# A change to a kernel

A Trainium2 kernel in raw Bass. Each change is traced through the code before it is run; then its result is given, and at the end why.

## The inputs

From the reference program:

~~~python
kernel_name = 'mk_decoder_postln_d1_seqx_r4_3bb6c2'
~~~

The reference program's inputs, by name, type and shape:

~~~text
x: float32 [8, 112, 256]
ctx_1024: float32 [8, 375, 256]
mask_Bx1xSxS2_ik1: int32 [8, 1, 112, 375]
L0_attn_Wq: float32 [256, 256]
L0_attn_bq: float32 [256]
L0_attn_Wk: float32 [2, 256, 256]
L0_attn_bk: float32 [2, 256]
L0_attn_Wv: float32 [2, 256, 256]
L0_attn_bv: float32 [2, 256]
L0_attn_Wo: float32 [256, 256]
L0_attn_bo: float32 [256]
L0_attn_ln_g: float32 [256]
L0_attn_ln_b: float32 [256]
L0_xattn_wq: float32 [256, 256]
L0_xattn_wk: float32 [256, 256]
L0_xattn_wv: float32 [256, 256]
L0_xattn_wo: float32 [256, 256]
L0_xattn_bq: float32 [256]
L0_xattn_bk: float32 [256]
L0_xattn_bv: float32 [256]
L0_xattn_bo: float32 [256]
L0_ffn_gate_w: float32 [8, 256]
L0_ffn_expert_bias: float32 [8]
L0_ffn_w_up: float32 [8, 352, 256]
L0_ffn_w_down: float32 [8, 256, 352]
L0_ffn_shared_w_up: float32 [352, 256]
L0_ffn_shared_w_down: float32 [256, 352]
~~~

## The kernel

This version passes the check below. Parts that the changes do not touch are left out, as marked.

~~~python
from contextlib import ExitStack
import numpy as np
import concourse.bass as bass
from concourse import mybir
F32 = mybir.dt.float32
BF16 = mybir.dt.bfloat16
F32R = mybir.dt.float32r
I32 = mybir.dt.int32
U32 = mybir.dt.uint32
ALU = mybir.AluOpType
ACT = mybir.ActivationFunctionType
AX = mybir.AxisListType
B, S, C = 8, 112, 256
T = 375
H, D = 16, 16
E, HID = 8, 352
P = 128
CT = C // P
KT, KP = 3, T // 3
TP = T + 1
HPT = P // D
HG = 4
NG = H // HG
UNITS = NG * KT
HT = 3
HLAST = HID - (HT - 1) * P
HIDP = HT * P
UP = 4
NUP = E * HT // UP
NPROJ = 5 * C
NQK = 3 * C
QKH = NQK // D
EPS = 1e-5
SHIFT = -20.0
MASKED = -1e30
NEWTON = 3
NSTEPS = 4 * NEWTON + 2
NROUTE, NSPLIT = 7, 4
MAGIC = float(0x5F3759DF)
C_ID, C_BLK, C_HM, C_TRI, C_END = 0, P, 2 * P, 2 * P + HPT, 2 * P + HPT + E * E
def program(nc, x_rows, x_cols, ctx_cols, mask_cols, consts, expert_pick, w_proj, b_proj, w_out1, b_out1, ln_g, ln_b,
            w_x, b_q2, b_k2, b_v2, b_out2, gate_w, expert_bias, w_up, w_down, sh_up, sh_down, out):
    with ExitStack() as ctx:
        def sb(name, shape, dt=F32):
            return ctx.enter_context(nc.sbuf_tensor(name, shape, dt))
        def two(name, shape, dt=F32):
            return [sb(f"{name}{n}", shape, dt) for n in range(2)]
        def bank(name):
            return ctx.enter_context(nc.psum_tensor(name, [P, 512], F32))
        def sem(name):
            return ctx.enter_context(nc.semaphore(name))
        def sems(name, n):
            return [sem(f"{name}{k}") for k in range(n)]
# ... lines 54 to 88 left out
        one_col = sb("one_col", [P, 1])
# ... lines 90 to 104 left out
        ysq = th
        ss = sb("ss", [S, QKH])
        ri = sb("ri", [S, QKH], U32)
        rr = [sb(f"rr{n}", [S, QKH]) for n in range(NEWTON)]
# ... lines 109 to 145 left out
        x2 = sb("x2", [S, C])
# ... lines 147 to 167 left out
        z3 = x2
        yo = two("yo", [S, C])
        pa0, pa1, pb, pv, pc, pd = bank("pa0"), bank("pa1"), bank("pb"), bank("pv"), bank("pc"), bank("pd")
# ... lines 171 to 183 left out
        a_tanh, a_y, a_sq, a_ss = sem("a_tanh"), sem("a_y"), sem("a_sq"), sem("a_ss")
        a_newton = sem("a_newton")
# ... lines 186 to 190 left out
        n_z, n_stat, n_rs, n_x = sems("n_z", 3), sems("n_stat", 3), sems("n_rs", 3), sems("n_x", 3)
# ... lines 192 to 194 left out
        k_mm, k_hi, k_lo, v_mm, v_out = (
            sems("k_mm", CT), sems("k_hi", CT), sems("k_lo", CT), sems("v_mm", 2), sems("v_out", 2))
# ... lines 197 to 201 left out
        c_x2T, c_x2Tc, c_gate, c_tanh = sem("c_x2T"), sem("c_x2Tc"), sem("c_gate"), sem("c_tanh")
# ... lines 203 to 206 left out
        c_sup, c_srelu, c_ssq, c_down = sem("c_sup"), sem("c_srelu"), sem("c_ssq"), sem("c_down")
        def turns(n, k, ring=2):
            return UNITS // ring * (n - 1) + k // ring + 1
        def bodies(eng, body):
            for i in range(-1, 2):
                body(i // 2, i % 2, True, i >= 0, i >= 1, False, i)
            with eng.Fori(1, B // 2 - 1) as j:
                for off in range(2):
                    body(j, off, True, True, True, True, 2 + off)
            for i in range(B - 2, B + 2):
                body(i // 2, i % 2, i + 1 < B, i < B, i - 1 < B, True, i)
        def tiled(ap, n):
            return ap.rearrange("p (t s) -> p t s", t=n)
        block = ctx.enter_context(nc.Block())
        @block.sync
        def _(sp):
            def rows(ap, n):
                return ap.rearrange("(a n) -> a n", a=1).broadcast_to([S, n])
            def tiles(ap):
                return ap.rearrange("(t p) n -> p t n", p=P)
            def load(batch, p):
                sp.dma_start(xc[p], x_cols[batch]).then_inc(in_x[p], 16)
                sp.dma_start(xr[p][:, :], x_rows[batch]).then_inc(in_x[p], 16)
                sp.dma_start(cc[p][:, :, 0:T], ctx_cols[batch]).then_inc(in_c[p], 16)
                sp.dma_start(mraw[p][:, :, :], mask_cols[batch]).then_inc(in_c[p], 16)
            sp.dma_start(cst[:, :], consts).then_inc(l_const, 16)
            for k in range(3):
                lo, hi = 2 * C * k, min(2 * C * k + 2 * C, NPROJ)
                sp.dma_start(wp[:, :, lo:hi], tiles(w_proj)[:, :, lo:hi]).then_inc(l_proj[k], 16)
                if k == 0:
                    sp.dma_start(xc[0], x_cols[0]).then_inc(in_x[0], 16)
                    sp.dma_start(xr[0][:, :], x_rows[0]).then_inc(in_x[0], 16)
                    sp.dma_start(bp[:, :], rows(b_proj, NPROJ)).then_inc(l_bias, 16)
            sp.dma_start(cc[0][:, :, 0:T], ctx_cols[0]).then_inc(in_c[0], 16)
            sp.dma_start(mraw[0][:, :, :], mask_cols[0]).then_inc(in_c[0], 16)
            sp.dma_start(wkv, w_x[1:3].rearrange("w (t p) n -> p w t n", p=P)).then_inc(l_x, 16)
            for m, w in enumerate((0, 3)):
                sp.dma_start(wqo[:, m, :, :], tiles(w_x[w])).then_inc(l_x, 16)
            sp.dma_start(bq2[:, :], b_q2).then_inc(l_x, 16)
            sp.dma_start(bk2[:, :], b_k2).then_inc(l_x, 16)
            sp.dma_start(lng[:, :], ln_g).then_inc(l_out, 16)
            sp.dma_start(lnb[:, :], ln_b).then_inc(l_out, 16)
            sp.dma_start(bv2[:, :], b_v2).then_inc(l_out, 16)
            sp.dma_start(wo1[:, :, :], tiles(w_out1)).then_inc(l_out, 16)
            sp.dma_start(bo1[:, :], rows(b_out1, C)).then_inc(l_out, 16)
            sp.dma_start(bo2[:, :], rows(b_out2, C)).then_inc(l_out, 16)
            load(1, 1)
            sp.dma_start(gw[:, :, :], tiles(gate_w)).then_inc(l_shared, 16)
            sp.dma_start(eb[:, :], rows(expert_bias, E)).then_inc(l_shared, 16)
            sp.dma_start(pick[:, :, :], expert_pick).then_inc(l_shared, 16)
            sp.dma_start(su[:, :, 0:HID], tiles(sh_up)).then_inc(l_shared, 16)
            sp.dma_start(sd[:, :, :], tiles(sh_down[0:(HT - 1) * P, :])).then_inc(l_shared, 16)
            sp.dma_start(sdl[:, :], sh_down[(HT - 1) * P:HID, :]).then_inc(l_shared, 16)
            def body(j, off, has_f, has_a, has_b, has_c, i):
                p = off
                n = 2 * j + off
                if 1 <= i < B - 1:
                    q = 1 - p
                    sp.wait_ge(a_xh, n)
                    sp.wait_ge(a_xl, n)
                    sp.wait_ge(a_xb, n)
                    sp.wait_ge(a_ch, n)
                    sp.wait_ge(a_cl, n)
                    sp.wait_ge(a_mneg, n)
                    load(n + 1, q)
                if has_c:
                    sp.wait_ge(n_x[2], n - 1)
                    sp.dma_start(out[n - 2], yo[p][:, :]).then_inc(stored[p], 16)
            bodies(sp, body)
            for p in range(2):
                sp.wait_ge(stored[p], 16 * (B // 2 + 1))
        @block.gpsimd
        def _(pool):
            nc.gpsimd.memset(one_col[:], 1.0).then_inc(c_pool, 1)
            nc.gpsimd.memset(shift_col[:], SHIFT).then_inc(c_pool, 1)
            nc.gpsimd.memset(neg_half[:], -0.5).then_inc(c_pool, 1)
# ... lines 283 to 286 left out
            def expert_up():
                for k in range(3):
                    pool.wait_ge(c_wh[k], 1)
                    pool.wait_ge(c_wl[k], 1)
                for t in range(CT):
                    pool.dma_start(wu[:, t, :, 0:HID], w_up.rearrange("e (t p) n -> t p e n", p=P)[t]).then_inc(l_moe, 16)
                nc.gpsimd.memset(wu[:, :, :, HID:HIDP], 0.0).then_inc(c_pad, 1)
                nc.gpsimd.memset(su[:, :, HID:HIDP], 0.0).then_inc(c_pad, 1)
            def expert_down():
                pool.wait_ge(c_kvh, 1)
                pool.wait_ge(c_kvl, 1)
                for t in range(HT - 1):
                    pool.dma_start(wd[:, t, :, :], w_down[:, t * P:(t + 1) * P, :].rearrange("e p n -> p e n")).then_inc(
                        l_moe, 16)
                pool.dma_start(wdl[:, :, :], w_down[:, (HT - 1) * P:HID, :].rearrange("e p n -> p e n")).then_inc(l_moe, 16)
            def rstd(s_in, s_out, ve, rs, n):
                pool.wait_ge(s_in, 3 * n)
                nc.gpsimd.tensor_tensor(rs[:, :], ve[:, :], neg_half[0:S, :], ALU.pow).then_inc(s_out, 1)
            def body(j, off, has_f, has_a, has_b, has_c, i):
                p, q = off, 1 - off
                n = 2 * j + off
                if i == -1:
                    pool.wait_ge(c_pool, 3)
                for w in range(NEWTON):
                    if has_a:
                        root = rr[w + 1] if w < NEWTON - 1 else ra
                        pool.wait_ge(a_newton, NSTEPS * n + 4 * w + 2)
                        nc.gpsimd.tensor_tensor(ra[:, :], rr[w][:, :], rr[w][:, :], ALU.mult).then_inc(a_newton, 1)
                        pool.wait_ge(a_newton, NSTEPS * n + 4 * w + 3)
                        nc.gpsimd.tensor_tensor(rb[:, :], ra[:, :], ss[:, :], ALU.mult).then_inc(a_newton, 1)
                        pool.wait_ge(a_newton, NSTEPS * n + 4 * w + 4)
                        pool.nop(nofuse=True)
                        nc.gpsimd.tensor_scalar(rb[:, :], rb[:, :], -0.5, 1.5, ALU.mult, ALU.add).then_inc(a_newton, 1)
                        pool.wait_ge(a_newton, NSTEPS * n + 4 * w + 5)
                        nc.gpsimd.tensor_tensor(root[:, :], rb[:, :], rr[w][:, :], ALU.mult).then_inc(a_newton, 1)
                if has_c:
                    rstd(n_stat[1], n_rs[1], ve_x[1], rs_x[1], n - 1)
                if has_b:
                    if has_c:
                        pool.wait_ge(n_x[1], n - 1)
                    pool.wait_ge(n_x[0], n)
                    if i == 1:
                        pool.wait_ge(n_z[2], 1)
                    nc.gpsimd.tensor_tensor(xb2[:, :], x1[q][:, :], bias2[:, :], ALU.add).then_inc(b_xb, 1)
                if has_f and i >= 0:
                    pool.wait_ge(a_xh, n + 2)
# ... lines 333 to 346 left out
                if has_a:
# ... lines 348 to 351 left out
                    else:
                        pool.wait_ge(n_x[0], n)
                    nc.gpsimd.tensor_tensor(xb1[:, :], xr[p][:, :], bias1[:, :], ALU.add).then_inc(a_xb, 1)
                if has_c:
                    pool.wait_ge(c_srelu, n - 1)
                    nc.gpsimd.tensor_tensor(hs2[:, :, :], hsr[:, :, :], hsr[:, :, :], ALU.mult).then_inc(c_ssq, 1)
                if has_f:
                    pool.wait_ge(a_ch, n + 2)
                    if i >= 0:
                        pool.wait_ge(v_mm[1], n + 1)
                    nc.gpsimd.tensor_tensor(ccl[:, :, :], cc[q], cch[:, :, :].bitcast(F32),
                                            ALU.subtract).then_inc(a_cl, 1)
                if has_a:
                    rstd(n_stat[0], n_rs[0], ve_x[0], rs_x[0], n + 1)
                if has_c:
                    for u in range(NUP - 1):
                        pool.wait_ge(c_relu[u % 2], NUP // 2 * (n - 2) + u // 2 + 1)
                        nc.gpsimd.tensor_tensor(h2[u][:, :, :], hr[u % 2][:, :, :], hr[u % 2][:, :, :],
                                                ALU.mult).then_inc(c_sq[u % 2], 1)
                if has_a:
                    pool.wait_ge(a_qh, n + 1)
                    if has_b:
                        pool.wait_ge(b_score[(UNITS - 1) % 2], turns(n, UNITS - 1))
                    nc.gpsimd.tensor_tensor(
                        qzh[:, 1, :, :], qh[:, 1, :].bitcast(F32).unsqueeze(1).broadcast_to([P, HPT, S]),
                        head_mask.unsqueeze(2).broadcast_to([P, HPT, S]), ALU.mult)
                if has_c:
                    rstd(n_stat[2], n_rs[2], ve_x[2], rs_x[2], n - 1)
# ... lines 380 to 383 left out
                if has_a:
                    pool.wait_ge(a_ql, n + 1)
                    nc.gpsimd.tensor_tensor(
                        qzl[:, 1, :, :], ql[:, 1, :].unsqueeze(1).broadcast_to([P, HPT, S]),
                        head_mask.unsqueeze(2).broadcast_to([P, HPT, S]), ALU.mult).then_inc(a_qz[1], 1)
            bodies(pool, body)
        @block.scalar
        def _(act):
            def narrow(dst, src, s_out):
                nc.scalar.copy(dst, src).then_inc(s_out, 1)
            for k in range(3):
                lo, hi = 2 * C * k, min(2 * C * k + 2 * C, NPROJ)
                act.wait_ge(c_wid[k], CT)
                narrow(wph[:, :, lo:hi], wp[:, :, lo:hi], c_wh[k])
                if k == 0:
                    act.wait_ge(in_x[0], 32)
                    narrow(xch[:, :, :], xc[0], a_xh)
            act.wait_ge(l_x, 80)
            narrow(wkvh[:, :, :, :], wkv, c_kvh)
            act.wait_ge(c_pool, 3)
            def body(j, off, has_f, has_a, has_b, has_c, i):
                p, q = off, 1 - off
                n = 2 * j + off
                def relu(u):
                    act.wait_ge(c_up[u % 2], NUP // 2 * (n - 2) + u // 2 + 1)
                    if u >= 2:
                        act.wait_ge(c_sq[u % 2], NUP // 2 * (n - 2) + u // 2)
                    nc.scalar.activation(hr[u % 2][:, :, :], tiled((pc, pb)[u % 2][:, 0:UP * S], UP),
                                         ACT.Relu).then_inc(c_relu[u % 2], 1)
                for k in range(UNITS):
                    if k == 0:
                        if has_c:
                            act.wait_ge(b_pv[(UNITS - 1) % 3], UNITS // 3 * (n - 1))
                            nc.scalar.copy(oT[:, :, :], tiled(pv[:, 0:NG * S], NG)).then_inc(b_oT, 1)
                    if has_a and k == 0:
                        act.wait_ge(a_y, n + 1)
                        nc.scalar.activation(ysq[:, :], y[:, :], ACT.Square, bias=one_col[0:S, :]).then_inc(a_sq, 1)
                    if has_a and k in (1, 2):
                        h = k - 1
                        act.wait_ge(k_mm[h], n + 1)
                        nc.scalar.activation(kTh[p][:, h, :], (pa1, pc)[h][:, 0:TP], ACT.Identity,
                                             bias=bk2[:, h:h + 1]).then_inc(k_hi[h], 1)
                    if has_c and k == 1:
                        act.wait_ge(b_obT, n - 1)
                        nc.scalar.copy(obT[:, :, :], tiled(pd[:, 0:CT * S], CT)).then_inc(b_obTc, 1)
                    if has_a and k == 3:
                        act.wait_ge(v_mm[0], n + 1)
                        nc.scalar.copy(va[p][:, 0:2, :, 0:D],
                                       pb[0:KP, :].rearrange("p (t h d) -> p t h d", t=2, d=D)).then_inc(v_out[0], 1)
                    if has_c and k == 6:
                        act.wait_ge(c_sT, n - 1)
                        nc.scalar.copy(sT[:, :], pc[0:3 * E, 0:S // 2].bitcast(BF16)).then_inc(c_sTc, 1)
                    if has_c and k == 4:
                        act.wait_ge(c_x2T, n - 1)
                        nc.scalar.copy(x2T[:, :, :], tiled(pc[:, 0:CT * S], CT)).then_inc(c_x2Tc, 1)
                    if has_a and k == 4:
                        act.wait_ge(a_qT, n + 1)
                        nc.scalar.copy(qT1[:, :, :], tiled(pa0[:, 0:CT * S], CT)).then_inc(a_qTc, 1)
                    if has_b:
                        act.wait_ge(b_clip[k % 2], turns(n, k))
                        if k >= 3:
# ... lines 445 to 447 left out
                        nc.scalar.activation(pe_[k % 3][:, :, :], uc[k % 2][:, :, :], ACT.Exp,
                                             bias=shift_col[0:KP, :]).then_inc(b_exp[k % 2], 1)
                    if has_a and k == 4:
                        act.wait_ge(v_mm[1], n + 1)
                        nc.scalar.copy(va[p][:, 2, :, 0:D],
                                       pb[0:KP, 0:C].rearrange("p (h d) -> p h d", d=D)).then_inc(v_out[1], 1)
                    if has_f and k == 7:
                        if i == -1:
                            act.wait_ge(c_ctxpad, 2)
                        else:
                            act.wait_ge(v_mm[1], n + 1)
                        act.wait_ge(in_c[q], 32 * (j + off + 1))
                        narrow(cch[:, :, :], cc[q], a_ch)
                    if has_c and k == 4:
                        act.wait_ge(c_gate, n - 1)
                        nc.scalar.activation(gt[:, :], pc[0:S, 0:E], ACT.Tanh, scale=0.5).then_inc(c_tanh, 1)
                    if has_f and i >= 0 and k == 4:
                        act.wait_ge(in_x[q], 32 * (j + off + 1))
                        act.wait_ge(a_proj[2], n + 1)
                        narrow(xch[:, :, :], xc[q], a_xh)
                    if has_c and k == 5:
                        act.wait_ge(c_sup, n - 1)
                        nc.scalar.activation(hsr[:, :, :], tiled(pc[:, 0:HT * S], HT), ACT.Relu).then_inc(c_srelu, 1)
                    if has_a and k == 6:
                        act.wait_ge(a_onT, n + 1)
                        nc.scalar.copy(onT[:, :, :], tiled(pa1[:, 0:CT * S], CT)).then_inc(a_onTc, 1)
                    if has_a and k == 9:
                        act.wait_ge(a_x1T, n + 1)
                        nc.scalar.copy(x1T[:, :, :], tiled(pa1[:, 0:CT * S], CT)).then_inc(a_x1Tc, 1)
                    if has_c and 8 <= k < 11:
                        relu(2 * (k - 8))
                        relu(2 * (k - 8) + 1)
                        if k == 10:
                            act.wait_ge(c_relu[1], NUP // 2 * (n - 1))
                            nc.scalar.activation(h2[NUP - 1][:, :, :], hr[1][:, :, :], ACT.Square).then_inc(c_sq[1], 1)
                    if has_a and k == 9:
                        act.wait_ge(a_qs, n + 1)
                        if has_b:
                            act.wait_ge(a_qz[1], n)
                        narrow(qh[:, :, :], qs[:, :, :], a_qh)
                    if has_f and k == 9:
                        act.wait_ge(a_z[1], n + 2)
                        nc.scalar.activation(th[:, :], z[:, 0:NQK], ACT.Tanh, scale=0.5).then_inc(a_tanh, 1)
            bodies(act, body)
        @block.vector
        def _(dve):
            dve.wait_ge(l_const, 16)
            for k in range(3):
                lo, hi = 2 * C * k, min(2 * C * k + 2 * C, NPROJ)
                dve.wait_ge(l_proj[k], 16)
                for t in range(CT):
                    diag = wp[:, t, lo:hi].rearrange("p (m c) -> p m c", c=C)[:, :, t * P:(t + 1) * P]
                    nc.vector.tensor_tensor(diag, diag, ident.unsqueeze(1).broadcast_to([P, (hi - lo) // C, P]),
                                            ALU.add).then_inc(c_wid[k], 1)
                if k == 0:
                    dve.wait_ge(a_xh, 1)
                    nc.vector.tensor_tensor(xcl[:, :, :], xc[0], xch[:, :, :].bitcast(F32),
                                            ALU.subtract).then_inc(a_xl, 1)
                dve.wait_ge(c_wh[k], 1)
                nc.vector.tensor_tensor(wpl[:, :, lo:hi], wp[:, :, lo:hi], wph[:, :, lo:hi].bitcast(F32),
                                        ALU.subtract).then_inc(c_wl[k], 1)
            def prepare():
                dve.wait_ge(l_out, 96)
                for t in range(CT):
                    nc.vector.tensor_scalar(wo1g[:, t, :], wo1[:, t, :], lng[:, t:t + 1], None, ALU.mult).then_inc(
                        c_wo, 1)
                for m, col in enumerate((lnb, bv2)):
                    nc.vector.tensor_copy(rep[:, m, :, :], col[:, :].unsqueeze(2).broadcast_to([P, CT, S])).then_inc(
                        c_rep, 1)
                nc.vector.tensor_copy(identb[:, :], ident).then_inc(c_id, 1)
                for p in range(2):
                    nc.vector.memset(yo[p][:, :], 0.0).then_inc(stored[p], 16)
            def statistics(m, src, n):
                dve.wait_ge(n_z[m], n + (m == 2))
                nc.vector.bn_stats(st_x[m][:, :], src[:, :]).then_inc(n_stat[m], 1)
                dve.wait_ge(n_stat[m], 3 * (n - 1) + 1)
                dve.nop(nofuse=True)
                nc.vector.bn_aggr(mv_x[m][:, :], st_x[m][:, :]).then_inc(n_stat[m], 1)
                dve.wait_ge(n_stat[m], 3 * (n - 1) + 2)
                nc.vector.tensor_scalar(ve_x[m][:, :], mv_x[m][:, 1:2], EPS, None, ALU.add).then_inc(n_stat[m], 1)
            def normalise(m, dst, src, n):
                dve.wait_ge(n_rs[m], n)
                nc.vector.tensor_scalar(dst[:, :], src[:, :], mv_x[m][:, 0:1], rs_x[m][:, 0:1], ALU.subtract,
                                        ALU.mult).then_inc(n_x[m], 1)
            def heads(ap):
                return ap.rearrange("p (h d) -> p h d", d=D)
            def over_d(ap):
                return ap.unsqueeze(2).broadcast_to([S, QKH, D])
            def body(j, off, has_f, has_a, has_b, has_c, i):
                p, q = off, 1 - off
                n = 2 * j + off
                def shifted(k):
                    lo, hi = 2 * C * k, min(2 * C * k + 2 * C, NPROJ)
                    dve.wait_ge(a_proj[k], n + 1 if k == 2 else n + 2)
                    if i == -1:
                        dve.wait_ge(l_bias, 16)
                    elif k == 0:
                        dve.wait_ge(a_states, n + 1)
                    nc.vector.tensor_tensor(z[:, lo:hi], (pa1, pa1, pa0)[k][0:S, 0:hi - lo], bp[:, lo:hi],
                                            ALU.add).then_inc(a_z[k], 1)
                for k in range(UNITS):
                    if has_b:
# ... lines 550 to 557 left out
                            out=uc[k % 2][:, :, :], in0=tiled(ps[k % 2][0:KP, 0:HG * S], HG),
                            scalar=-100.0, in1=mk[q][:, k % KT, :].unsqueeze(1).broadcast_to([KP, HG, S]),
                            op0=ALU.max, op1=ALU.min).then_inc(b_clip[k % 2], 1)
                    if has_c and k == 0:
                        dve.wait_ge(b_otr, n - 1)
                        packed = pd[0:S, :].rearrange("p (h d) -> p h d", d=2 * D)
                        nc.vector.reciprocal(rec[:, :], packed[:, :, D:D + 1].rearrange("p h a -> p (h a)")).then_inc(
                            b_rec, 1)
                        dve.wait_ge(b_rec, n - 1)
                        nc.vector.tensor_tensor(heads(ob[:, :]), packed[:, :, 0:D],
                                                rec[:, :].unsqueeze(2).broadcast_to([S, H, D]), ALU.mult).then_inc(
                                                    b_o, 1)
                    if has_f and k == 8:
                        shifted(1)
                    if i == -1 and k == 8:
                        dve.wait_ge(c_kvh, 1)
                        nc.vector.tensor_tensor(wkvl[:, :, :, :], wkv, wkvh[:, :, :, :].bitcast(F32),
                                                ALU.subtract).then_inc(c_kvl, 1)
                    if has_a and k == 9:
                        dve.wait_ge(in_c[p], 32 * (j + 1))
                        nc.vector.tensor_scalar(mk[p][:, :, :], mraw[p][:, :, :], 0.0, MASKED, ALU.is_equal,
                                                ALU.mult).then_inc(a_mneg, 1)
                        dve.wait_ge(a_mneg, n + 1)
                        nc.vector.tensor_scalar(mk[p][:, :, :], mk[p][:, :, :], 100.0, None, ALU.add).then_inc(a_mk, 1)
                    if has_a and k == 0:
                        dve.wait_ge(a_sq, n + 1)
                        nc.vector.tensor_reduce(ss[:, :], heads(ysq[:, :]), AX.X, ALU.add).then_inc(a_ss, 1)
                        dve.wait_ge(a_ss, n + 1)
                        nc.vector.tensor_scalar(ri[:, :], ss[:, :].bitcast(U32), 1, None,
                                                ALU.logical_shift_right).then_inc(a_newton, 1)
                        dve.wait_ge(a_newton, NSTEPS * n + 1)
                        nc.vector.tensor_scalar(rr[0][:, :].bitcast(U32), ri[:, :], -1.0, MAGIC, ALU.mult,
                                                ALU.add).then_inc(a_newton, 1)
                    if has_a and k == 1:
                        shifted(2)
                    if has_c and k == 2:
                        dve.wait_ge(b_wo, n - 1)
                        dve.wait_ge(b_xb, n - 1)
                        nc.vector.tensor_tensor(z2[:, :], pd[0:S, 0:C], xb2[:, :], ALU.add).then_inc(n_z[1], 1)
                        statistics(1, z2, n - 1)
                    if has_a and k in (1, 2):
                        h = k - 1
                        dve.wait_ge(k_hi[h], n + 1)
                        nc.vector.scalar_tensor_tensor(
                            out=kTl[p][:, h, :], in0=(pa1, pc)[h][:, 0:TP], scalar=bk2[:, h:h + 1],
                            in1=kTh[p][:, h, :].bitcast(F32), op0=ALU.add, op1=ALU.subtract).then_inc(k_lo[h], 1)
                    if i == 0 and k == 2:
                        prepare()
                    if has_c and k == 3:
                        normalise(1, x2, z2, n - 1)
                    if has_a and k == 2:
                        dve.wait_ge(a_newton, NSTEPS * (n + 1))
                        nc.vector.tensor_tensor(nrm[:, :], ra[:, :], ss[:, :], ALU.mult).then_inc(a_nrm, 1)
                        dve.wait_ge(a_nrm, n + 1)
                        nc.vector.tensor_scalar(rb[:, :], nrm[:, :], 2e-6, None, ALU.add).then_inc(a_nrme, 1)
                        dve.wait_ge(a_nrme, n + 1)
                        nc.vector.reciprocal(rn[:, :], rb[:, :]).then_inc(a_rn, 1)
                        dve.wait_ge(a_rn, n + 1)
                        nc.vector.scalar_tensor_tensor(out=heads(yn[:, :]), in0=heads(y[:, :]), scalar=1.0,
                                                       in1=over_d(rn[:, :]), op0=ALU.add,
                                                       op1=ALU.mult).then_inc(a_yn, 1)
                    if has_a and k == 4:
                        dve.wait_ge(a_states, n + 1)
                        if i >= 1:
                            dve.wait_ge(a_out, n)
                        nc.vector.scalar_tensor_tensor(
                            out=st0[:, :, :], in0=tiled(pa1[:, 0:CT * P], CT),
                            scalar=1.0 / (S * S), in1=block_mask.unsqueeze(1).broadcast_to([P, CT, P]),
                            op0=ALU.mult, op1=ALU.mult).then_inc(a_st0, 1)
                        dve.wait_ge(a_st0, n + 1)
                        nc.vector.tensor_tensor(st[:, :, :], tiled(pa1[:, CT * P:2 * CT * P], CT),
                                                st0[:, :, :], ALU.mult).then_inc(a_st, 1)
                    if has_c and k == 4:
                        dve.wait_ge(c_tanh, n - 1)
                        nc.vector.tensor_scalar(sc[:, :], gt[:, :], 0.5, 0.5, ALU.mult, ALU.add).then_inc(
                            c_route, 1)
                        dve.wait_ge(c_route, NROUTE * (n - 2) + 1)
                        nc.vector.tensor_tensor(bs[:, :], sc[:, :], eb[:, :], ALU.add).then_inc(c_route, 1)
                        dve.wait_ge(c_route, NROUTE * (n - 2) + 2)
                        mine = bs[:, :].unsqueeze(2).broadcast_to([S, E, E])
# ... lines 638 to 640 left out
                        dve.wait_ge(c_route, NROUTE * (n - 2) + 4)
                        nc.vector.tensor_tensor(cmp[:, :, 1, :], eqs[:, :, :], lower, ALU.mult).then_inc(c_route, 1)
                        dve.wait_ge(c_route, NROUTE * (n - 2) + 5)
                        nc.vector.tensor_reduce(rank[:, :], cmp[:, :, :, :].rearrange("p e a f -> p e (a f)"), AX.X,
                                                ALU.add).then_inc(c_route, 1)
                        dve.wait_ge(c_route, NROUTE * (n - 2) + 6)
                        nc.vector.scalar_tensor_tensor(out=ssel[:, :], in0=rank[:, :], scalar=1.5, in1=sc[:, :],
                                                       op0=ALU.is_lt, op1=ALU.mult).then_inc(c_route, 1)
                    if has_a and k == 5:
                        dve.wait_ge(a_out, n + 1)
# ... lines 651 to 654 left out
                        dve.wait_ge(a_stat, 3 * n + 2)
                        nc.vector.tensor_scalar(ve_a[:, :], mv_a[:, 1:2], EPS, None, ALU.add).then_inc(a_stat, 1)
                    if has_f and k == 5:
                        shifted(0)
                    if has_a and k == 5:
                        dve.wait_ge(a_rs, n + 1)
                        nc.vector.tensor_scalar(on[:, :], pa0[0:S, 0:C], mv_a[:, 0:1], rs_a[:, 0:1], ALU.subtract,
                                                ALU.mult).then_inc(a_on, 1)
                    if i == 0 and k == 6:
                        dve.wait_ge(c_bias_mm, 1)
                        nc.vector.tensor_tensor(bias1[:, :], pd[0:S, 0:C], bo1[:, :], ALU.add).then_inc(c_bias, 1)
                        nc.vector.tensor_tensor(bias2[:, :], pd[0:S, C:2 * C], bo2[:, :], ALU.add).then_inc(n_z[2], 1)
                    if has_a and not has_c and k == 7:
                        dve.wait_ge(a_wo, n + 1)
                        dve.wait_ge(a_xb, n + 1)
                        nc.vector.tensor_tensor(z1[:, :], pa0[0:S, 0:C], xb1[:, :], ALU.add).then_inc(n_z[0], 1)
                        statistics(0, z1, n + 1)
                        normalise(0, x1[p], z1, n + 1)
                    if has_c and k == 7:
                        for g in range(2):
                            dve.wait_ge(c_bc[g], n - 1)
                            for t in range(CT):
                                last = nc.vector.tensor_tensor(
                                    xs[:, t, 4 * g:4 * g + 4, :], tiled((pc, pb)[g][:, 0:4 * S], 4),
                                    x2T[:, t, :].unsqueeze(1).broadcast_to([P, 4, S]), ALU.mult)
                            last.then_inc(c_xs[g], 1)
                            if has_a and g == 0:
                                dve.wait_ge(a_wo, n + 1)
                                dve.wait_ge(a_xb, n + 1)
                                nc.vector.tensor_tensor(z1[:, :], pa0[0:S, 0:C], xb1[:, :], ALU.add).then_inc(n_z[0], 1)
                                statistics(0, z1, n + 1)
                    if has_a and has_c and k == 7:
                        normalise(0, x1[p], z1, n + 1)
                    if has_a and k == 9:
                        dve.wait_ge(a_q2, n + 1)
                        if has_b:
                            dve.wait_ge(a_qz[1], n)
                        for t in range(CT):
                            last = nc.vector.tensor_scalar(qs[:, t, :], pa0[:, t * S:(t + 1) * S], bq2[:, t:t + 1], 0.25,
                                                           ALU.add, ALU.mult)
                        last.then_inc(a_qs, 1)
                    if has_a and k == 10:
                        spread = head_mask.unsqueeze(2).broadcast_to([P, HPT, S])
                        dve.wait_ge(a_qh, n + 1)
                        nc.vector.tensor_tensor(ql[:, :, :], qs[:, :, :], qh[:, :, :].bitcast(F32),
                                                ALU.subtract).then_inc(a_ql, 1)
                        nc.vector.tensor_tensor(
                            qzh[:, 0, :, :], qh[:, 0, :].bitcast(F32).unsqueeze(1).broadcast_to([P, HPT, S]), spread,
                            ALU.mult)
                        dve.wait_ge(a_ql, n + 1)
                        nc.vector.tensor_tensor(
                            qzl[:, 0, :, :], ql[:, 0, :].unsqueeze(1).broadcast_to([P, HPT, S]), spread,
                            ALU.mult).then_inc(a_qz[0], 1)
                if has_c:
                    dve.wait_ge(c_down, n - 1)
                    nc.vector.tensor_tensor(z3[:, :], pd[0:S, 0:C], x2[:, :], ALU.add).then_inc(n_z[2], 1)
                    statistics(2, z3, n - 1)
                if has_f:
                    dve.wait_ge(a_tanh, n + 2)
                    if i >= 0:
                        dve.wait_ge(a_states, n + 1)
                    nc.vector.scalar_tensor_tensor(out=y[:, :], in0=th[:, :], scalar=1.0, in1=z[:, 0:NQK],
                                                   op0=ALU.add, op1=ALU.mult).then_inc(a_y, 1)
                if has_c:
                    dve.wait_ge(stored[p], 16 * j)
                    normalise(2, yo[p], z3, n - 1)
            bodies(dve, body)
        @block.tensor
        def _(pe):
            pe.wait_ge(l_const, 16)
            pe.wait_ge(c_va, 2)
            def product(dst, lhs, rhs):
                for t in range(CT):
                    last = nc.tensor.matmul(dst, lhs(t), rhs(t), start=(t == 0), stop=(t == CT - 1))
                return last
            def product3(dst, lhs, lhs_low, rhs, rhs_low):
                for t in range(CT):
                    nc.tensor.matmul(dst, lhs(t), rhs(t), start=(t == 0), stop=False)
                    nc.tensor.matmul(dst, lhs(t), rhs_low(t), start=False, stop=False)
                    last = nc.tensor.matmul(dst, lhs_low(t), rhs(t), start=False, stop=(t == CT - 1))
                return last
            def turn(dst, src):
                for t in range(CT):
                    last = nc.tensor.transpose(dst[:, t * S:(t + 1) * S], src[:, t * P:(t + 1) * P], ident[0:S, 0:S])
                return last
            def biases():
                pe.wait_ge(l_out, 96)
                pe.wait_ge(c_rep, 2)
                for m in range(2):
                    for t in range(CT):
                        last = nc.tensor.matmul(pd[0:S, m * C:(m + 1) * C], rep[:, m, t, :],
                                                wo1[:, t, :] if m == 0 else wqo[:, 1, t, :], start=(t == 0),
                                                stop=(t == CT - 1))
                last.then_inc(c_bias_mm, 1)
            def body(j, off, has_f, has_a, has_b, has_c, i):
                p, q = off, 1 - off
                n = 2 * j + off
                def score(k):
                    g, kt = divmod(k, KT)
                    t, h0 = divmod(g * HG, HPT)
                    if k == 0:
                        pe.wait_ge(a_qz[0], n)
                        pe.wait_ge(k_lo[1], n)
                    if g * HG == HPT and kt == 0:
                        pe.wait_ge(a_qz[1], n)
# ... lines 760 to 769 left out
                def weigh(k):
                    g, kt = divmod(k, KT)
                    pe.wait_ge(b_exp[k % 2], turns(n, k))
                    if k == 0:
                        pe.wait_ge(v_out[1], n)
                    if k == 0 and i >= 2:
                        pe.wait_ge(b_oT, n - 1)
                    for h in range(HG):
                        last = nc.tensor.matmul(pv[2 * D * h:2 * D * (h + 1), g * S:(g + 1) * S],
                                                va[q][:, kt, g * HG + h, :], pe_[k % 3][:, h, :],
                                                start=(kt == 0), stop=(kt == KT - 1))
                    last.then_inc(b_pv[k % 3], 1)
                def up(u):
                    if u < 2:
                        pe.wait_ge(c_xs[u], n - 1)
                    else:
                        pe.wait_ge(c_relu[u % 2], NUP // 2 * (n - 2) + u // 2)
                    for m in range(UP):
                        e, ht = divmod(u * UP + m, HT)
                        last = product((pc, pb)[u % 2][:, m * S:(m + 1) * S],
                                       lambda t: wu[:, t, e, ht * P:(ht + 1) * P], lambda t: xs[:, t, e, :])
                    last.then_inc(c_up[u % 2], 1)
                def down(u):
                    pe.wait_ge(c_sq[u % 2], NUP // 2 * (n - 2) + u // 2 + 1)
                    for m in range(UP):
                        e, ht = divmod(u * UP + m, HT)
                        lhs, rhs = h2[u][:, m, :], wd[:, ht % 2, e, :]
                        if ht == HT - 1:
                            lhs, rhs = h2[u][0:HLAST, m, :], wdl[:, e, :]
                        last = nc.tensor.matmul(pd[0:S, 0:C], lhs, rhs, start=False, stop=(u == NUP - 1 and m == UP - 1))
                    if u == NUP - 1:
                        last.then_inc(c_down, 1)
                def project(k):
                    lo, hi = 2 * C * k, min(2 * C * k + 2 * C, NPROJ)
                    if k == 0:
                        pe.wait_ge(a_xl, n + 2)
                    if k == 1 and i == -1:
                        pe.wait_ge(a_z[0], 1)
                    if i == (0 if k == 2 else -1):
                        pe.wait_ge(c_wl[k], 1)
                    elif k == 2:
                        pe.wait_ge(a_qs, n)
                    product3((pa1, pa1, pa0)[k][0:S, 0:hi - lo], lambda t: xch[:, t, :], lambda t: xcl[:, t, :],
                             lambda t: wph[:, t, lo:hi], lambda t: wpl[:, t, lo:hi]).then_inc(a_proj[k], 1)
                def keys(h):
                    if h == 0:
                        pe.wait_ge(a_cl, n + 1)
                        if i == 0:
                            pe.wait_ge(c_kvl, 1)
                        if i == 0:
                            pe.wait_ge(a_z[1], 1)
                    product3((pa1, pc)[h][:, 0:TP], lambda t: wkvh[:, 0, t, h * P:(h + 1) * P],
                             lambda t: wkvl[:, 0, t, h * P:(h + 1) * P], lambda t: cch[:, t, :],
                             lambda t: ccl[:, t, :]).then_inc(k_mm[h], 1)
                def values(kts):
                    for m, kt in enumerate(kts):
                        last = product3(pb[0:KP, m * C:(m + 1) * C], lambda t: cch[:, t, kt * KP:(kt + 1) * KP],
                                        lambda t: ccl[:, t, kt * KP:(kt + 1) * KP], lambda t: wkvh[:, 1, t, :],
                                        lambda t: wkvl[:, 1, t, :])
                    return last
                for k in range(UNITS):
                    if has_b:
                        score(k)
                    if k == 0 and has_c:
                        pe.wait_ge(b_oT, n - 1)
                        pe.wait_ge(n_z[2], n - 1)
                        for g in range(NG):
                            last = nc.tensor.transpose(pd[0:S, g * P:(g + 1) * P], oT[:, g, :], ident)
                        last.then_inc(b_otr, 1)
                    if k == 0 and has_a:
                        project(2)
                    if k in (1, 2) and has_a:
                        keys(k - 1)
                    if k == 1 and has_c:
                        pe.wait_ge(b_o, n - 1)
                        turn(pd, ob).then_inc(b_obT, 1)
                    if has_b and k >= 2:
                        weigh(k - 2)
                    if k == 2:
                        if has_c:
                            pe.wait_ge(b_obTc, n - 1)
                            product(pd[0:S, 0:C], lambda t: obT[:, t, :], lambda t: wqo[:, 1, t, :]).then_inc(b_wo, 1)
                    if k == 3:
                        if has_a:
                            if i >= 1:
                                pe.wait_ge(v_out[1], n)
                            values((0, 1)).then_inc(v_mm[0], 1)
                    if k == 4:
                        if has_a:
                            pe.wait_ge(a_yn, n + 1)
                            pe.wait_ge(a_z[2], n + 1)
                            pe.wait_ge(k_lo[0], n + 1)
                            turn(pa0, yn).then_inc(a_qT, 1)
                            for m in range(2):
                                for t in range(CT):
                                    last = nc.tensor.matmul(
                                        pa1[:, (m * CT + t) * P:(m * CT + t + 1) * P],
                                        yn[:, C * (m + 1) + t * P:C * (m + 1) + (t + 1) * P],
                                        z[:, NQK + m * C + t * P:NQK + m * C + (t + 1) * P], start=True, stop=True)
                            last.then_inc(a_states, 1)
                        if has_c:
                            pe.wait_ge(n_x[1], n - 1)
                            if has_a:
                                pe.wait_ge(k_lo[1], n + 1)
                            turn(pc, x2).then_inc(c_x2T, 1)
                        if has_a:
                            pe.wait_ge(v_out[0], n + 1)
                            values((2,)).then_inc(v_mm[1], 1)
                        if has_c:
                            if i == 2:
                                pe.wait_ge(l_shared, 96)
                                pe.wait_ge(c_pad, 2)
                                pe.wait_ge(c_id, 1)
                            pe.wait_ge(c_x2Tc, n - 1)
                            product(pc[0:S, 0:E], lambda t: x2T[:, t, :], lambda t: gw[:, t, :]).then_inc(c_gate, 1)
                        if has_a:
                            pe.wait_ge(a_st, n + 1)
                            pe.wait_ge(a_qTc, n + 1)
                            for t in range(CT):
                                last = nc.tensor.matmul(pa0[0:S, t * P:(t + 1) * P], qT1[:, t, :], st[:, t, :],
                                                        start=True, stop=True)
                            last.then_inc(a_out, 1)
                    if k == 5:
                        if has_c:
                            pe.wait_ge(c_tanh, n - 1)
                            for ht in range(HT):
                                last = product(pc[:, ht * S:(ht + 1) * S], lambda t: su[:, t, ht * P:(ht + 1) * P],
                                               lambda t: x2T[:, t, :])
                            last.then_inc(c_sup, 1)
                    if has_f and k == 5:
                        project(0)
                    if k == 6:
                        if has_c:
                            pe.wait_ge(c_split, NSPLIT * (n - 1))
                            pe.wait_ge(c_srelu, n - 1)
                            nc.tensor.transpose(pc[0:3 * E, 0:S // 2].bitcast(BF16),
                                                s3[:, :, :].rearrange("p a e -> p (a e)"),
                                                identb[0:S, 0:S]).then_inc(c_sT, 1)
                        if has_a:
                            pe.wait_ge(a_on, n + 1)
                            if has_f:
                                pe.wait_ge(a_z[0], n + 2)
                            turn(pa1, on).then_inc(a_onT, 1)
                        if i == 0:
                            biases()
                    if k == 7:
                        if has_c:
                            pe.wait_ge(c_sTc, n - 1)
                            if has_a:
                                pe.wait_ge(v_out[1], n + 1)
                            for g in range(2):
                                for e in range(4):
                                    last = nc.tensor.matmul((pc, pb)[g][:, e * S:(e + 1) * S], pick[:, 4 * g + e, :],
                                                            sT[:, :], start=True, stop=True)
                                last.then_inc(c_bc[g], 1)
                        if has_c:
                            pe.wait_ge(c_ssq, n - 1)
                            for ht in range(HT):
                                lhs, rhs = hs2[:, ht, :], sd[:, ht % 2, :]
                                if ht == HT - 1:
                                    lhs, rhs = hs2[0:HLAST, ht, :], sdl[:, :]
                                nc.tensor.matmul(pd[0:S, 0:C], lhs, rhs, start=(ht == 0), stop=False)
                    if k == 7:
                        if has_a:
# ... lines 934 to 936 left out
                            product(pa0[0:S, 0:C], lambda t: onT[:, t, :], lambda t: wo1g[:, t, :]).then_inc(a_wo, 1)
                    if has_f and k == 7:
                        project(1)
                    if has_a and k == 9:
                        pe.wait_ge(n_x[0], n + 1)
                        if has_f:
                            pe.wait_ge(a_z[1], n + 2)
                        turn(pa1, x1[p]).then_inc(a_x1T, 1)
                    if has_c and 8 <= k < 11:
                        if k == 8 and i == 2:
# ... lines 947 to 967 left out
def _consts():
    i = np.arange(P)
    c = np.zeros((P, C_END), np.float32)
    c[:, C_ID:C_ID + P] = i[:, None] == i[None, :]
    c[:, C_BLK:C_BLK + P] = (i[:, None] // D) == (i[None, :] // D)
    c[:, C_HM:C_HM + HPT] = (i[:, None] // D) == np.arange(HPT)[None, :]
    e = np.arange(E)
    c[:, C_TRI:C_TRI + E * E] = (e[None, :] < e[:, None]).reshape(1, E * E)
    return c
def kernel(**inputs):
# ... lines 978 to 981 left out
    def cols(v):
        v = np.swapaxes(v, -1, -2)
        return np.moveaxis(v.reshape(v.shape[:-2] + (CT, P, v.shape[-1])), -3, -2)
    def col(v):
        return v.reshape(CT, P).T
# ... lines 987 to 1019 left out
    for name, v in arrays.items():
        v = np.ascontiguousarray(v)
        feeds[f"in_{name}"] = v
        args.append(nc.dram_tensor(f"in_{name}", v.shape, mybir.dt.from_np(v.dtype), kind="ExternalInput").ap())
    args.append(nc.dram_tensor("out_0", (B, S, C), F32, kind="ExternalOutput").ap())
# ... lines 1025 to 1028 left out
~~~

## The check

Each version is built for the chip and then run in the instruction-level simulator with its race detector on. The run must end, and the outputs must be finite and agree with the reference within bounds. A version can fail by a data race, a semaphore race, a deadlock, NaN or inf, wrong values, a read of memory that it has not written, or a refusal by the build. The simulator fills memory that was never written with NaN and refuses most reads of bytes that still belong to an earlier tile.

## Change 1, to the kernel above

~~~diff
--- before.py
+++ after.py
@@ -415,9 +415,6 @@
                         if has_c:
                             act.wait_ge(b_pv[(UNITS - 1) % 3], UNITS // 3 * (n - 1))
                             nc.scalar.copy(oT[:, :, :], tiled(pv[:, 0:NG * S], NG)).then_inc(b_oT, 1)
-                    if has_a and k == 0:
-                        act.wait_ge(a_y, n + 1)
-                        nc.scalar.activation(ysq[:, :], y[:, :], ACT.Square, bias=one_col[0:S, :]).then_inc(a_sq, 1)
                     if has_a and k in (1, 2):
                         h = k - 1
                         act.wait_ge(k_mm[h], n + 1)
@@ -488,6 +485,9 @@
                     if has_f and k == 9:
                         act.wait_ge(a_z[1], n + 2)
                         nc.scalar.activation(th[:, :], z[:, 0:NQK], ACT.Tanh, scale=0.5).then_inc(a_tanh, 1)
+                    if has_f and k == 11:
+                        act.wait_ge(a_y, n + 2)
+                        nc.scalar.activation(ysq[:, :], y[:, :], ACT.Square, bias=one_col[0:S, :]).then_inc(a_sq, 1)
             bodies(act, body)
         @block.vector
         def _(dve):
@@ -579,15 +579,6 @@
                                                 ALU.mult).then_inc(a_mneg, 1)
                         dve.wait_ge(a_mneg, n + 1)
                         nc.vector.tensor_scalar(mk[p][:, :, :], mk[p][:, :, :], 100.0, None, ALU.add).then_inc(a_mk, 1)
-                    if has_a and k == 0:
-                        dve.wait_ge(a_sq, n + 1)
-                        nc.vector.tensor_reduce(ss[:, :], heads(ysq[:, :]), AX.X, ALU.add).then_inc(a_ss, 1)
-                        dve.wait_ge(a_ss, n + 1)
-                        nc.vector.tensor_scalar(ri[:, :], ss[:, :].bitcast(U32), 1, None,
-                                                ALU.logical_shift_right).then_inc(a_newton, 1)
-                        dve.wait_ge(a_newton, NSTEPS * n + 1)
-                        nc.vector.tensor_scalar(rr[0][:, :].bitcast(U32), ri[:, :], -1.0, MAGIC, ALU.mult,
-                                                ALU.add).then_inc(a_newton, 1)
                     if has_a and k == 1:
                         shifted(2)
                     if has_c and k == 2:
@@ -705,16 +696,25 @@
                         nc.vector.tensor_tensor(
                             qzl[:, 0, :, :], ql[:, 0, :].unsqueeze(1).broadcast_to([P, HPT, S]), spread,
                             ALU.mult).then_inc(a_qz[0], 1)
-                if has_c:
-                    dve.wait_ge(c_down, n - 1)
-                    nc.vector.tensor_tensor(z3[:, :], pd[0:S, 0:C], x2[:, :], ALU.add).then_inc(n_z[2], 1)
-                    statistics(2, z3, n - 1)
                 if has_f:
                     dve.wait_ge(a_tanh, n + 2)
                     if i >= 0:
                         dve.wait_ge(a_states, n + 1)
                     nc.vector.scalar_tensor_tensor(out=y[:, :], in0=th[:, :], scalar=1.0, in1=z[:, 0:NQK],
                                                    op0=ALU.add, op1=ALU.mult).then_inc(a_y, 1)
+                if has_c:
+                    dve.wait_ge(c_down, n - 1)
+                    nc.vector.tensor_tensor(z3[:, :], pd[0:S, 0:C], x2[:, :], ALU.add).then_inc(n_z[2], 1)
+                    statistics(2, z3, n - 1)
+                if has_f:
+                    dve.wait_ge(a_sq, n + 2)
+                    nc.vector.tensor_reduce(ss[:, :], heads(ysq[:, :]), AX.X, ALU.add).then_inc(a_ss, 1)
+                    dve.wait_ge(a_ss, n + 2)
+                    nc.vector.tensor_scalar(ri[:, :], ss[:, :].bitcast(U32), 1, None,
+                                            ALU.logical_shift_right).then_inc(a_newton, 1)
+                    dve.wait_ge(a_newton, NSTEPS * (n + 1) + 1)
+                    nc.vector.tensor_scalar(rr[0][:, :].bitcast(U32), ri[:, :], -1.0, MAGIC, ALU.mult,
+                                            ALU.add).then_inc(a_newton, 1)
                 if has_c:
                     dve.wait_ge(stored[p], 16 * j)
                     normalise(2, yo[p], z3, n - 1)
@@ -855,6 +855,14 @@
                                 pe.wait_ge(v_out[1], n)
                             values((0, 1)).then_inc(v_mm[0], 1)
                     if k == 4:
+                        if has_c:
+                            pe.wait_ge(n_x[1], n - 1)
+                            if has_a:
+                                pe.wait_ge(k_lo[1], n + 1)
+                            turn(pc, x2).then_inc(c_x2T, 1)
+                        if has_a:
+                            pe.wait_ge(v_out[0], n + 1)
+                            values((2,)).then_inc(v_mm[1], 1)
                         if has_a:
                             pe.wait_ge(a_yn, n + 1)
                             pe.wait_ge(a_z[2], n + 1)
@@ -867,14 +875,6 @@
                                         yn[:, C * (m + 1) + t * P:C * (m + 1) + (t + 1) * P],
                                         z[:, NQK + m * C + t * P:NQK + m * C + (t + 1) * P], start=True, stop=True)
                             last.then_inc(a_states, 1)
-                        if has_c:
-                            pe.wait_ge(n_x[1], n - 1)
-                            if has_a:
-                                pe.wait_ge(k_lo[1], n + 1)
-                            turn(pc, x2).then_inc(c_x2T, 1)
-                        if has_a:
-                            pe.wait_ge(v_out[0], n + 1)
-                            values((2,)).then_inc(v_mm[1], 1)
                         if has_c:
                             if i == 2:
                                 pe.wait_ge(l_shared, 96)
~~~

### Trace

1. The diff, hunk by hunk.
 - ACT: the Square (reads `y`, writes `ysq`, which is `th`, increments `a_sq`) leaves k == 0 under `has_a`.
 - ACT: the Square returns at k == 11 under `has_f`, waiting for `a_y` at n + 2.
 - DVE: the reduce into `ss`, the shift into `ri` and the seed `rr[0]` leave k == 0.
 - DVE tail: the order is now `y`, then `z3` with `statistics(2)`, then the moved reduce and seed with n + 1 for n, then `normalise(2)`. Semaphores: `a_y`, `a_sq`, `a_ss`, `a_newton`, `n_z[2]`.
 - PE, k == 4: `turn(pc, x2)` and `values((2,))` into `pb` now precede `turn(pa0, yn)` and the state matmuls into `pa1`.

2. Trip counts. `UNITS` is 4 * 3 = 12, so k == 11 exists and is last. `has_f` holds for i = -1 to 6 and `has_a` for i = 0 to 7, eight each. In body i = -1, j = -1 and off = 1 give n = -1: `a_y` goes to 1, Square waits for 1 and raises `a_sq` to 1, DVE waits for 1. In i = 3, `a_y` goes to 5 and both waits ask for 5. In i = 6 the values are 8. Body 7 does neither and uses what body 6 left. The counts agree.

3. `a_newton`. `NSTEPS` is 14: two increments on DVE and twelve on pool. In i = -1 DVE waits for 14 * 0 + 1 = 1 and then raises it to 2; pool in body 0 opens with a wait for 14 * 0 + 2. DVE in body 0 at k == 2 waits for 14, then in the tail makes 15, waits for 14 * 1 + 1 = 15, makes 16; pool in body 1 waits for 16. Could the tail increments mix with pool's twelve? DVE has waited for `NSTEPS * (n + 1)` at k == 2, so all twelve are in before the tail. No wait can be met by the wrong increment.

4. Early overwrites of `ss`, `ri` and `rr[0]`. Pool reads `ss` and `rr[0]` in the Newton rounds of body n; DVE reads `ss` for `nrm`. The tail of body n comes after the k == 2 wait on 14(n + 1), which covers every pool read, and after `a_nrm`, waited for by DVE itself. The new writes are ordered behind the old reads. `ra` and `rb` are rewritten by pool in body n + 1 only after the seed's increment, which DVE issues after having waited for `a_nrm`, `a_nrme` and `a_rn`. Closed.

5. `th` shared with `ysq`. Tanh at k == 9 writes it, DVE reads it for `y`, and Square overwrites it only after `act.wait_ge(a_y, n + 2)`. The reduce reads it after `a_sq`. The next Tanh waits for `a_z[1]`, produced by `shifted(1)` at k == 8 of the next body. Queue order is not completion on VectorE, as the Trainium skill warns on its DVE page; here DVE has waited for `a_ss`, so the reduce is complete before `shifted(1)` is issued. Closed by that wait.

6. `y`. Its next use on DVE is `yn` at k == 2 of the next body. The removed k == 0 wait on `a_sq` had also proved `y` finished; the tail wait on `a_sq` does so now, since Square itself waited for `a_y`. A later rewrite of `y`, or of `yn` should it share bytes with `y`, also follows that wait. The initial `one_col` is covered by `act.wait_ge(c_pool, 3)` before the bodies. Allocation lines for `th` and `y` are left out, so any further sharing cannot be read.

7. Does the tail deadlock? DVE issues `y` after needing `a_tanh` (ACT k == 9) and `a_states` (PE k == 4). ACT at k == 11 first performs its exponential, whose clip DVE issues in its own k == 11, then waits for `a_y`, which DVE issues before it waits for `a_sq`. Between them DVE waits for `c_down`: this needs the PE downs, pool squares and ACT relus, the last at k == 10, all before ACT's Square. Pool's `rstd` for m = 2 precedes its Newton rounds of the next body. No cycle in the printed lines. Had Square stood before `relu` in k, it would differ; it does not.

8. Ordering lost at k == 0. The old `a_sq` wait put DVE behind ACT's `oT` copy as well; DVE's read of `pd` there has its own `b_otr`. Pool's Newton wait no longer places pool after DVE's k == 0. Pool's next writes keep their own waits: `rs_x[1]` behind `n_stat[1]`, `xb2` behind `n_x[1]` or `n_x[0]`, `xb1` behind `n_x[0]`, `hs2` behind `c_srelu`. Lines 333 to 351 are partly left out.

9. The swapped `y` and `z3`. `z3` is `x2`, and `y` touches neither `x2` nor `pd`. `n_z[2]` still rises once per `has_c` body; PE's k == 0 write of `pd` waits for it. `statistics(2)` still precedes the pool `rstd`, and `normalise(2)` still waits for `n_rs[2]`. Closed.

10. PE at k == 4, banks. `turn(pc, x2)` keeps `k_lo[1]` at n + 1; DVE's low part waits for `k_hi[1]`, so both readers of `pc` are finished. `values((2,))` keeps `v_out[0]` at n + 1, which is ACT's read of `pb`. `pa0` and `pa1` keep `a_z[2]`, `k_lo[0]` and `a_yn`. No wait was dropped, and the PSUM collision rule in the Trainium skill is met by the same readers' semaphores.

11. PE at k == 4, cycles. The first wait is now `n_x[1]` at n - 1: DVE k == 3, needing `n_rs[1]` from pool after its Newton rounds, whose seed came in the previous tail. `yn` is computed at DVE k == 2, and DVE asks for `a_states` only at k == 4, after that normalise. `v_out[0]` comes from ACT k == 3. ACT at k == 4 takes `c_x2T`, then `a_qT`, then `v_mm[1]`; PE delivers all three with no wait on ACT's k == 4 between them. The gate still follows.

12. Does an earlier `v_mm[1]` or `c_x2T` release something the states guarded? `v_mm[1]` guards `cch`, `ccl` and `va`, whose matmuls are before it. `x2T` readers on DVE precede `n_x[1]`. The states' `z` columns are protected by `a_states` in `shifted(0)`, ahead of `shifted(1)`. Nothing slips.

13. Weighing. No fault follows from the printed lines. The riskiest new access is Square's early overwrite of `th`, closed by `act.wait_ge(a_y, n + 2)`, with `dve.wait_ge(a_ss, n + 2)` guarding the following Tanh. The remaining doubt is unprinted aliasing. The forecast is that the version passes.

Verdict before the run: it passes the check (chance of passing: 90 in 100).

### Result

The version passed the check.

## Why change 1 passed

A near version deadlocked:

~~~text
DeadlockException: Deadlock detected!
simulate(): machine quiescent with 21 timeline(s) still parked — deadlock:
  core 0 I-1462: parked on SemWait { wait: SyncWait { sync_type: semaphore, id: 152, ant_name: Some("a_newton"), wait_mode: sem_ge_imm, wait_value: Some(2), wait_reg: None }, receive_overhead_ns: 7 }
  core 0 I-213: parked on SemWait { wait: SyncWait { sync_type: semaphore, id: 152, ant_name: Some("a_newton"), wait_mode: sem_ge_imm, wait_value: Some(2), wait_reg: None }, receive_overhead_ns: 35 }
[cut]
~~~

From that version to this one:

~~~diff
--- before.py
+++ after.py
@@ -713,5 +713,5 @@
                     nc.vector.tensor_scalar(ri[:, :], ss[:, :].bitcast(U32), 1, None,
                                             ALU.logical_shift_right).then_inc(a_newton, 1)
-                    dve.wait_ge(a_newton, NSTEPS * (n + 1) + 2)
+                    dve.wait_ge(a_newton, NSTEPS * (n + 1) + 1)
                     nc.vector.tensor_scalar(rr[0][:, :].bitcast(U32), ri[:, :], -1.0, MAGIC, ALU.mult,
                                             ALU.add).then_inc(a_newton, 1)
~~~

The easiest place to break is the seed chain, moved to the DVE tail and recounted for batch n + 1. DVE itself owns the first two of the `NSTEPS` = 14 increments. The shift ends in `.then_inc(a_newton, 1)`, DVE then runs `dve.wait_ge(a_newton, NSTEPS * (n + 1) + 1)`, and only after that does the seed write add the second increment.

In the first body n = -1: the shift makes 1, the wait asks for 1, the seed makes 2, and pool's first Newton round in body 0, `NSTEPS * n + 4 * w + 2`, waits for 2.

The near version asked for `NSTEPS * (n + 1) + 2`, which is 2, at a point where only 1 can exist. The missing increment sits on the seed instruction behind that wait in the same queue, so DVE blocks itself and pool's wait for 2 never ends. The message prints two parks on `a_newton` with `wait_value: Some(2)`, likely these two; it does not name their engines. The rule comes from the code: a wait cannot count an increment issued behind it in its own stream.

Two other moved waits also match their producers: `act.wait_ge(a_y, n + 2)` and `dve.wait_ge(a_sq, n + 2)` ask for 1 in the first body, after one increment each.

The trace in hindsight. The forecast was right. Step 3 decided it: it counts 1 after the shift, a wait for 1, the seed to 2 and pool's wait for 2, which is exactly what the near version upset. Step 2 supports it with the counts of `a_y` and `a_sq`.

Step 7 rested partly on left-out lines, since the calls that issue `down` and part of `score` are not printed; the pass settles its question of a tail cycle in the simulator. Its aside that an earlier Square "would differ" was not run. The doubts on unprinted aliasing (step 6) and on the partly hidden pool lines (step 8) produced no reported fault in this run, which settles nothing about the chip.

To carry over. When a chain of semaphore steps moves into the previous iteration's tail, recount each wait for the first trip, and check that it asks for no increment issued behind it on the same engine.
